# A change to a kernel

A Trainium2 kernel in raw Bass. Each change is traced through the code before it is run; then its result is given, and at the end why.

## The inputs

From the reference program:

~~~python
kernel_name = 'mk_flamingo_gated_d2_seqx_r8_5703f4'
~~~

The reference program's inputs, by name, type and shape:

~~~text
x: float32 [2, 512, 128]
ctx_768: float32 [2, 154, 96]
mask_BxS2_bk0: bool [2, 154]
g_xattn: float32 [2]
g_ffn: float32 [2]
L0_xattn_ln_x_g: float32 [96]
L0_xattn_ln_x_b: float32 [96]
L0_xattn_ln_l_g: float32 [128]
L0_xattn_ln_l_b: float32 [128]
L0_xattn_qn_g: float32 [64]
L0_xattn_kn_g: float32 [64]
L0_xattn_Wq: float32 [128, 128]
L0_xattn_Wkv: float32 [256, 96]
L0_xattn_Wlkv: float32 [256, 128]
L0_xattn_Wo: float32 [128, 128]
L0_xattn_bo: float32 [128]
L0_ffn_Wr: float32 [128, 8]
L0_ffn_Wg: float32 [8, 128, 512]
L0_ffn_Wu: float32 [8, 128, 512]
L0_ffn_Wd: float32 [8, 512, 128]
L1_xattn_wq: float32 [128, 128]
L1_xattn_bq: float32 [128]
L1_xattn_wk: float32 [96, 128]
L1_xattn_bk: float32 [128]
L1_xattn_wv: float32 [96, 128]
L1_xattn_bv: float32 [128]
L1_xattn_wo: float32 [128, 128]
L1_xattn_bo: float32 [128]
L1_ffn_Ws1: float32 [128, 512]
L1_ffn_bs1: float32 [512]
L1_ffn_Ws2: float32 [256, 128]
L1_ffn_bs2: float32 [128]
L1_ffn_We1: float32 [12, 128, 768]
L1_ffn_be1: float32 [12, 768]
L1_ffn_We2: float32 [12, 384, 128]
L1_ffn_be2: float32 [12, 128]
L1_ffn_Wr: float32 [128, 12]
L1_ffn_br: float32 [12]
~~~

## The kernel

This version passes the check below. Parts that the changes do not touch are left out, as marked.

~~~python
from contextlib import ExitStack
import concourse.bass as bass
from concourse import mybir
from concourse.alu_op_type import AluOpType as ALU
ACT = mybir.ActivationFunctionType
AX = mybir.AxisListType
F32 = mybir.dt.float32
F32R = mybir.dt.float32r
U8 = mybir.dt.uint8
I32 = mybir.dt.int32
P = 128
B, S, D = 2, 512, 128
T = B * S // P
TB = S // P
N = B * S
# ... lines 16 to 20 left out
E0, E1 = 8, 12
# ... lines 22 to 28 left out
COLS = 512
class Layer:
    def __init__(self, experts, blocks, function, shared_blocks):
        self.experts, self.blocks, self.function = experts, blocks, function
        self.shared_blocks = shared_blocks
        self.pairs = experts // 2
        self.steps = 4 * blocks
        self.all_experts = experts + (1 if shared_blocks else 0)
    def place(self, s, last):
        if last and s >= self.steps and self.shared_blocks:
            r = s - self.steps
            return 4 + r // self.shared_blocks, r % self.shared_blocks, self.shared_blocks
        return s // self.blocks, s % self.blocks, self.blocks
    def last_steps(self):
        return self.steps + 2 * self.shared_blocks
def flamingo(nc, A, out):
    with ExitStack() as ctx:
# ... lines 46 to 49 left out
        xres = sb("xres", [P, T, D])
        z = sb("z", [P, T, D])
        zT = sb("zT", [P, N])
        ident = sb("ident", [P, P])
        sel = sb("sel", [P, 13, P], F32R)
# ... lines 55 to 57 left out
        half = sb("half", [P, 32])
        stats = sb("stats", [P, T, 6])
        mv = sb("mv", [P, T, 2])
        rstd = sb("rstd", [P, T])
# ... lines 62 to 69 left out
        tg = sb("tg", [P, 4])
# ... lines 71 to 76 left out
        br = sb("br", [P, E1])
        wr0 = sb("wr0", [P, E0])
        wr1 = sb("wr1", [P, E1])
# ... lines 80 to 85 left out
        woT = sb("woT", [P, P])
        w1 = sb("w1", [P, 2, P])
# ... lines 88 to 90 left out
        be2 = sb("be2", [P, P])
# ... lines 92 to 94 left out
        mcol = sb("mcol", [P, 4])
        pad1 = sb("pad1", [P, 1])
        qkv = sb("qkv", [P, T, 3 * P])
# ... lines 98 to 111 left out
        small = sb("small", [P, 16, T * 12])
        comb_st = sb("comb_st", [P, T, P])
        combT = sb("combT", [P, N], F32R)
        comb_w = sb("comb_w", [P, T, 13])
        biases = sb("biases", [P, 2, 6])
        selp = sb("selp", [P, 2, P], F32R)
        selpk = sb("selpk", [P, P], F32R)
        raw = sb("raw", [P, 2, 1536])
# ... lines 120 to 133 stand in the diff
        const_ready, zeroed = sem("const_ready"), sem("zeroed")
        var_ready, rstd_ready, z_ready, zT_psum, zT_ready = (
            sem(n) for n in ("var_ready", "rstd_ready", "z_ready", "zT_psum", "zT_ready"))
# ... lines 137 to 144 left out
        mx_psum, mx_used, zh_ready, zl_ready = (sem(n) for n in ("mx_psum", "mx_used", "zh_ready", "zl_ready"))
# ... lines 146 to 149 left out
        beT_psum, beT_ready, yinit_psum, y_init = (sem(n) for n in ("beT_psum", "beT_ready", "yinit_psum", "y_init"))
        shift_staged, shift_psum, shift_ready = sem("shift_staged"), sem("shift_psum"), sem("shift_ready")
        scores_ready, probs_ready, pv_done = sem("scores_ready"), sem("probs_ready"), sem("pv_done")
        oT_ready, o_psum, res_ready = sem("oT_ready"), sem("o_psum"), sem("res_ready")
        route_psum, gap_ready, e_ready, comb_staged, comb_psum, comb_ready = (
            sem(n) for n in ("route_psum", "gap_ready", "e_ready", "comb_staged", "comb_psum", "comb_ready"))
        y_turned, y_added, out_done = sem("y_turned"), sem("y_added"), sem("out_done")
        ffn_sem = [{n: sem(f"{n}_{i}") for n in (
# ... lines 158 to 160 left out
        LAYERS = [Layer(E0, 4, ACT.Silu, 0), Layer(E1, 3, ACT.Gelu, 2)]
        def bcast(ap, *shape):
            return ap.broadcast_to(list(shape))
        def linked(eng, link):
            count = [0]
            def do(ins, wait=True):
                count[0] += 1
                ins.then_inc(link, 1)
                if wait:
                    eng.wait_ge(link, count[0])
# ... lines 171 to 174 left out
        q_s0 = q_s[:, 0:2048].rearrange("p (h n) -> p h n", h=H0)
        k_a0 = k_a[:, :].rearrange("p (s b h k) -> p s b h k", s=2, b=B, h=H0)
        k_b0 = k_b[:, :].rearrange("p (s b h k) -> p s b h k", s=2, b=B, h=H0)
        v_a0 = v_a[:, 0:2560].rearrange("p (t h c) -> p t h c", h=H0, c=P)
        v_b0 = v_b[:, 0:512].rearrange("p (b h c) -> p b h c", b=B, h=H0)
# ... lines 180 to 182 left out
        k_a1 = k_a[:, 0:4096].rearrange("p (b g j k) -> p b g j k", b=B, g=G1, j=4)
# ... lines 184 to 189 stand in the diff
            x_rows = A["x"].rearrange("b (t p) d -> p (b t) d", p=P)
            sp.dma_start(xres[:, :, :], x_rows).then_inc(x_in, 16)
# ... lines 192 to 194 left out
            for dst, src in (
# ... lines 196 to 199 left out
                sp.dma_start(dst, src).then_inc(w0_in, 16)
            for dst, src in (
# ... lines 202 to 211 left out
                sp.dma_start(dst, src).then_inc(vec_in, 16)
            sp.wait_ge(const_ready, 1)
            for b in range(B):
                sp.dma_start(mcol8[:, b:b + 1], A["mask_BxS2_bk0"][b, 0:P].unsqueeze(1)).then_inc(vec_in, 16)
                for j in range(H0):
                    sp.dma_start(mcol8[64 * j:64 * j + KR, 2 + b:3 + b],
                                 A["mask_BxS2_bk0"][b, P:CK].unsqueeze(1)).then_inc(vec_in, 16)
# ... lines 219 to 311 left out
        def _(pool):
# ... lines 313 to 325 left out
            def power(count, dst, exponents, x=None):
                pool.wait_ge(var_ready, count)
                pool.tensor_tensor(dst, dst if x is None else x, exponents, ALU.pow).then_inc(rstd_ready, 1)
# ... lines 329 to 355 left out
            def ffn(layer, between):
# ... lines 357 to 382 left out
                if layer == 1:
                    pool.wait_ge(beT_ready, 1)
                    pool.wait_ge(ffn_sem[0]["down_done"], LAYERS[0].pairs * LAYERS[0].steps + 2)
# ... lines 386 to 389 left out
                with pool.Fori(0, L.pairs - 1) as k:
                    for b in range(2):
                        used = L.steps * k + (b + 1) * 2 * L.blocks
                        pool.wait_ge(q["hid_ready"], used + 1)
# ... lines 394 to 399 left out
                for b in range(2):
                    used = L.steps * k + (b + 1) * 2 * L.blocks
                    if b == 0 and L.shared_blocks:
                        pool.wait_ge(q["hid_ready"], used + 1)
# ... lines 404 to 409 left out
                if L.shared_blocks:
# ... lines 411 to 417 stand in the diff
                pool.memset(v_a[:, :], 0.0).then_inc(zeroed, 1)
# ... lines 419 to 447 stand in the diff
                    act.wait_ge(q["hid_ready"], g + 2)
                    act.wait_ge(q["down_done"], g + 1)
                    copy(hh[:, s % 2, :], ps[:, 2 + s % 4, :]).then_inc(q["hh_ready"], 1)
                    if j == 0:
                        m, n = 4 * k + u, u % 2
# ... lines 453 to 489 stand in the diff
            copy(wcat[:, :], ps[:, 2, 0:3 * P])
            copy(wkvT[:, :], ps[0:DC, 3, 0:2 * P])
            copy(woT[:, :], ps[:, 3, 2 * P:3 * P]).then_inc(wT_ready, 1)
# ... lines 493 to 506 left out
            for m in range(2):
                act.wait_ge(zT_psum, m + 1)
                act.activation(zT[:, m * COLS:(m + 1) * COLS], ps[:, m, :], ACT.Identity,
                               scale=colv[:, 0:1], bias=colv[:, 1:2]).then_inc(zT_ready, 1)
# ... lines 511 to 514 left out
            for t in range(T):
                act.wait_ge(proj_psum, t + 1)
                copy(qkv[:, t, :], ps[:, t % 4, 0:3 * P]).then_inc(proj_used, 1)
# ... lines 518 to 530 left out
            for i in range(0, 16, 2):
                act.wait_ge(turn_psum, i + 1)
                copy(turned_to0(i), turned_bank0(i)).then_inc(turned_a, 1)
            for m in range(2):
                act.wait_ge(shift_psum, m + 1)
# ... lines 536 to 552 stand in the diff
            for t in range(T + 1):
# ... lines 554 to 556 left out
                if t >= 2:
                    act.wait_ge(q1_full_psum, t - 1)
# ... lines 559 to 594 stand in the diff
                    pe.wait_ge(q["y_used"], m + 1)
                    pe.matmul(ps[:, 6 + n, :], selp[:, b, :], combT[:, n * COLS:(n + 1) * COLS],
                              start=True, stop=True).then_inc(q["c_ready"], 1)
                def down(k, s, last):
                    u, j, blocks = L.place(s, last)
# ... lines 600 to 604 left out
                    pe.wait_ge(q["hl_ready"], g + 3)
                    w = slice((2 * blocks + j) * P, (2 * blocks + j + 1) * P)
                    bank = ps[:, 6 + n, :]
                    pe.matmul(bank, wl[:, b, w], hh[:, s % 2, :], start=(j == 0), stop=False)
                    pe.matmul(bank, wh[:, b, w], hl[:, s % 2, :], start=False, stop=False)
                    pe.matmul(bank, wh[:, b, w], hh[:, s % 2, :], start=False, stop=(j == blocks - 1))\
# ... lines 611 to 636 stand in the diff
                    scores(u, ps[:, u % 4, :]).then_inc(scores_ready, 1)
# ... lines 638 to 670 stand in the diff
                pe.wait_ge(q["y_summed"], units + 2)
                for t in range(T):
                    last = turn(ps[:, t // 4, t % 4 * P:(t % 4 + 1) * P], yT[:, t * P:(t + 1) * P])
# ... lines 674 to 682 left out
            turn(ps[:, 3, 2 * P:3 * P], wo0[:, :]).then_inc(wT_psum, 1)
            pe.wait_ge(ctx_in, 32)
            pe.wait_ge(cz_ready, 4)
            for bank, src in ((4, ctx_z), (5, ctx_rows)):
                for b in range(B):
# ... lines 688 to 694 stand in the diff
                last = pe.matmul(ps[:, 6 + m // 2, m % 2 * 256:m % 2 * 256 + 256], cT[:, m, :], wkvT[:, :],
                                 start=True, stop=True)
            last.then_inc(cproj_psum, 1)
            pe.wait_ge(zT_ready, 2)
# ... lines 699 to 705 left out
            for i in range(16):
                pe.wait_ge(staged, 2 if i < 4 else 3)
                if i >= 8:
                    done = turned_v if i % 2 else turned_a
                    pe.wait_ge(done, (i - 8) // 2 + 1)
# ... lines 711 to 728 left out
            for t in range(T):
                last = turn(ps[:, t // 4, t % 4 * P:(t % 4 + 1) * P], comb_st[:, t, :])
                if t % 4 == 3:
# ... lines 732 to 764 stand in the diff
            turn_result(0)
            pe.wait_ge(w1_in, N_W1)
            turn(ps[:, 7, 0:P], beR[:, :]).then_inc(beT_psum, 1)
# ... lines 768 to 772 left out
            for i in range(4):
                if i == 1:
                    pe.wait_ge(beT_ready, 1)
                for g in range(G1):
# ... lines 777 to 783 stand in the diff
                                 w1[:, 0, :], start=True, stop=True)
# ... lines 785 to 787 left out
            def turn_queries(t, bank, done):
# ... lines 789 to 791 left out
                last.then_inc(done, 1)
# ... lines 793 to 809 left out
            def scores1(u, bank):
# ... lines 811 to 814 left out
            def values1(u, p):
# ... lines 816 to 821 left out
                    v = v_a1[:, b, a, (4 * c + j) * P:(4 * c + j + 1) * P]
# ... lines 823 to 836 stand in the diff
            turn_result(1)
        @block.vector
        def _(dve):
            do = linked(dve, dve_link)
            def statistics(x, st, out_mv, parts):
                for i, (rows, m) in enumerate(parts):
# ... lines 843 to 855 stand in the diff
                dve.wait_ge(gate_ready, 1)
                dve.wait_ge(z_ready, T * (index + 1))
# ... lines 858 to 883 stand in the diff
                def row(i):
                    return small[:, i, 0:T]
                def over(i, n=experts):
# ... lines 887 to 898 stand in the diff
                    do(dve.tensor_tensor(v(3), v(source), over(13 + i), ALU.is_equal))
                    do(dve.tensor_tensor(v(3), v(3), first, ALU.mult))
# ... lines 901 to 904 left out
                dve.tensor_tensor(row(15), row(14), row(13), ALU.subtract).then_inc(gap_ready, 1)
# ... lines 906 to 913 left out
                cols = LAYERS[layer].all_experts
                w = comb_w[:, :, 0:cols]
                do(dve.tensor_tensor(comb_w[:, :, 0:experts], v(9), v(10), ALU.add))
                if cols > experts:
                    do(dve.tensor_copy(comb_w[:, :, experts:cols], tg[:, 3:4].unsqueeze(1).broadcast_to([P, T, 1])))
                do(dve.tensor_copy(comb_st[:, :, 0:cols].bitcast(F32R), w))
                dve.tensor_tensor(comb_st[:, :, LO:LO + cols].bitcast(F32R), w, comb_st[:, :, 0:cols], ALU.subtract)\
# ... lines 921 to 939 stand in the diff
                    dve.wait_ge(q["hh_ready"], g + 1)
                    dve.wait_ge(q["down_done"], g + 1)
                    dve.tensor_tensor(hl[:, s % 2, :], ps[:, 2 + s % 4, :], hh[:, s % 2, :].bitcast(F32),
                                      ALU.subtract).then_inc(q["hl_ready"], 1)
                def weigh(k, u, end):
                    m, n = 4 * k + u, u % 2
                    dve.wait_ge(q["down_done"], L.steps * k + end + 2)
# ... lines 947 to 965 stand in the diff
                    if j == blocks - 1:
                        weigh(k, u, s)
            def add_result(layer):
                for m in range(2):
                    dve.wait_ge(y_turned, 2 * layer + m + 1)
                    part = xres[:, 4 * m:4 * m + 4, :].rearrange("p t d -> p (t d)")
                    dve.tensor_tensor(part, part, ps[:, m, :], ALU.add).then_inc(y_added, 1)
# ... lines 973 to 977 left out
            dve.tensor_scalar(crstd[0:KR, 2:4], cmv[0:KR, 2:4, 1:2].rearrange("p a o -> p (a o)"), LN_EPS, None,
                              ALU.add).then_inc(var_ready, 1)
            dve.wait_ge(rstd_ready, 1)
            for m in range(4):
                rows = slice(0, P if m < 2 else KR)
# ... lines 983 to 989 stand in the diff
            do(dve.tensor_scalar(mcol[:, :], mcol8[:, :], BIG, -BIG, ALU.mult, ALU.add))
            do(dve.tensor_tensor(gqk[:, :], gq[:, :], gk[:, :], ALU.mult))
            do(dve.tensor_scalar(gqk[:, :], gqk[:, :], HD0 ** -0.5, None, ALU.mult))
# ... lines 993 to 997 left out
            dve.tensor_scalar(css[:, :, :], css[:, :, :], 1.0 / HD0, RMS_EPS2, ALU.mult, ALU.max).then_inc(var_ready, 1)
            dve.wait_ge(rstd_ready, 3)
            do(dve.tensor_tensor(ckeys, ckeys, crn[:, :, :].unsqueeze(3).broadcast_to([P, 4, H0, HD0]), ALU.mult))
            dve.wait_ge(zeroed, 5)
            for rows, blocks, heads in ((slice(0, P), slice(0, 2), slice(0, 2)),
                                        (slice(0, 64), slice(2, 4), slice(0, 1)), (slice(64, P), slice(2, 4), slice(1, 2))):
                src = ckeys[rows, blocks, heads, :]
# ... lines 1005 to 1015 left out
            dve.tensor_scalar(ss[:, :, :], ss[:, :, :], 1.0 / HD0, RMS_EPS2, ALU.mult, ALU.max).then_inc(var_ready, 1)
            dve.wait_ge(rstd_ready, 4)
# ... lines 1018 to 1046 left out
            pair = mx[:, :, 0:4].rearrange("p t (h i) -> p t h i", h=H0)
            do(dve.tensor_reduce(small[:, 0, 0:2 * T].rearrange("p (t h) -> p t h", t=T), pair, AX.X, ALU.max))
# ... lines 1049 to 1062 stand in the diff
                dve.wait_ge(kv1_psum, 1)
                do(dve.tensor_tensor(ckv[:, 2 * m:2 * m + 2, :], ps[:, 4 + m, :].rearrange("p (b c) -> p b c", b=B),
                                     b1[:, 1:3, :].rearrange("p a c -> p (a c)").unsqueeze(1).broadcast_to([P, B, 2 * P]),
                                     ALU.add))
            dve.wait_ge(zeroed, 11)
            for rows, blocks, j in [(slice(0, P), slice(0, 2), None)] + \
                    [(slice(32 * j, 32 * j + 32), slice(2, 4), j) for j in range(4)]:
                heads = slice(0, H1) if j is None else slice(j, H1, 4)
                src = ckv[rows, blocks, 0:P].rearrange("p m (h d) -> p m h d", h=H1)[:, :, heads, :]
                dst = st_k1[rows, blocks, heads, :]
# ... lines 1073 to 1082 left out
            for j in range(4):
                rows = slice(32 * j, 32 * j + 32)
                src = ckv[rows, 2:4, P:2 * P].rearrange("p b (g j d) -> p b g j d", g=G1, j=4)[:, :, :, j, :]
# ... lines 1086 to 1088 left out
            for m in range(2):
# ... lines 1090 to 1094 left out
                src = dst.rearrange("p t (h d) -> p t h d", h=H1)
# ... lines 1096 to 1100 left out
            for i in range(4):
                dve.wait_ge(k1_psum, i + 1)
                bank = ps[:, (6, 7, 4, 5)[i], :].rearrange("p (g k) -> p g k", g=G1)
                if i >= 2:
                    dve.tensor_copy(k_b1[:, i - 2, :, :], bank).then_inc(k1_ready, 1)
# ... lines 1106 to 1110 left out
            for t in range(T):
# ... lines 1112 to 1118 left out
                                          [:, :, 0:KR], AX.X, ALU.max).then_inc(mx1_used, 1)
                dve.wait_ge(mx1_used, 5 * t + 5)
# ... lines 1121 to 1130 stand in the diff
_INS = ["x", "ctx_768", "mask_BxS2_bk0", "g_xattn", "g_ffn", "L0_xattn_ln_x_g", "L0_xattn_ln_x_b",
        "L0_xattn_ln_l_g", "L0_xattn_ln_l_b", "L0_xattn_qn_g", "L0_xattn_kn_g", "L0_xattn_Wq", "L0_xattn_Wkv",
# ... lines 1133 to 1150 left out
~~~

## The check

Each version is built for the chip and then run in the instruction-level simulator with its race detector on. The run must end, and the outputs must be finite and agree with the reference within bounds. A version can fail by a data race, a semaphore race, a deadlock, NaN or inf, wrong values, a read of memory that it has not written, or a refusal by the build. The simulator fills memory that was never written with NaN and refuses most reads of bytes that still belong to an earlier tile.

## Change 1, to the kernel above

~~~diff
--- before.py
+++ after.py
@@ -120,14 +120,15 @@
         wh = sb("wh", [P, 2, 1536], F32R)
         wl = sb("wl", [P, 2, 1536], F32R)
         zh, zl = q_s[:, 0:N], q_s[:, N:2 * N]
+        free = qkv[:, :, :].rearrange("p t c -> p (t c)")
         hh = q_s[:, 2 * N:3 * N].rearrange("p (a n) -> p a n", a=2)
         hl = q_s[:, 3 * N:4 * N].rearrange("p (a n) -> p a n", a=2)
-        act_out = qkv[:, :, :].rearrange("p t c -> p (t c)")[:, 0:N].rearrange("p (a n) -> p a n", a=2)
-        yT = qkv[:, :, :].rearrange("p t c -> p (t c)")[:, 2 * N:3 * N]
+        act_out = free[:, 0:N].rearrange("p (a n) -> p a n", a=2)
+        yT = free[:, 2 * N:3 * N]
         oT = zT
         cbs = probs[:, 0:2, :]
         ytmp = probs[:, 2:4, :]
-        rcp = act_out
+        rcp = z[0:64, TB:T, :].rearrange("p t d -> p (t d)")
         ps = ctx.enter_context(nc.psum_tensor("ps", [P, BANKS, COLS], F32))
         dve_link, act_link, pool_link = sem("dve_link"), sem("act_link"), sem("pool_link")
         x_in, ctx_in, w0_in, vec_in, w1_in = (sem(n) for n in ("x_in", "ctx_in", "w0_in", "vec_in", "w1_in"))
@@ -184,6 +185,10 @@
         k_b1 = k_b[:, :].rearrange("p (b g k) -> p b g k", b=B, g=G1)
         v_a1 = v_a[:, :].rearrange("p (b a c) -> p b a c", b=B, a=2)
         v_b1 = v_b[:, :].rearrange("p (b a c) -> p b a c", b=B, a=2)
+        OWN = (5, 7)
+        PROJECT0, TURN0, ROUTE0 = 14, 17, 20
+        PROJECT1, TURN1, ROUTE1 = 25, 31, 35
+        LEAD = 3
         block = ctx.enter_context(nc.Block())
         @block.sync
         def _(sp):
@@ -411,7 +416,8 @@
                     for n in range(2):
                         add_y(4 * k + 4 + n, n)
             def before_layer0():
-                power(5, rstd[:, :], half[:, 0:T])
+                power(5, rstd[:, 0:TB], half[:, 0:TB])
+                power(6, rstd[:, TB:T], half[:, 0:TB])
                 do(pool.memset(yT[:, :], 0.0))
                 pool.sem_inc(ffn_sem[0]["y_summed"], 2)
                 pool.memset(stage[:, :], 0.0).then_inc(zeroed, 1)
@@ -419,29 +425,33 @@
                 pool.memset(v_b[:, :], 0.0).then_inc(zeroed, 1)
                 pool.memset(k_a[:, :].bitcast(F32), 0.0).then_inc(zeroed, 1)
             def before_layer1():
-                power(7, rstd[:, :], half[:, 0:T])
+                power(8, rstd[:, 0:TB], half[:, 0:TB])
+                power(9, rstd[:, TB:T], half[:, 0:TB])
                 pool.wait_ge(y_init, 2)
                 pool.sem_inc(ffn_sem[1]["y_summed"], 2)
             ffn(0, before_layer0)
-            power(6, rstd[:, :], half[:, 0:T])
+            power(7, rstd[:, :], half[:, 0:T])
             ffn(1, before_layer1)
         @block.scalar
         def _(act):
             def copy(dst, src):
                 return act.activation(dst, src, ACT.Copy)
+            def gate(layer, k, s, last):
+                L, q = LAYERS[layer], ffn_sem[layer]
+                u, j, blocks = L.place(s, last)
+                g = L.steps * k + s
+                act.wait_ge(q["g_ready"], g + 1)
+                act.wait_ge(q["hid_ready"], max(g, 1) if isinstance(g, int) else g)
+                bias = 0.0
+                if layer == 1:
+                    act.wait_ge(q["up_split"], 2 * k + u // 2 + 1)
+                    bias = biases[:, (u // 2) % 2, blocks + j:blocks + j + 1]
+                act.activation(act_out[:, s % 2, :], ps[:, s % 2, :], L.function, bias=bias)\
+                    .then_inc(q["act_ready"], 1)
+            def first_gate(layer):
+                gate(layer, 0, 0, False)
             def ffn(layer):
                 L, q = LAYERS[layer], ffn_sem[layer]
-                def gate(k, s, last):
-                    u, j, blocks = L.place(s, last)
-                    g = L.steps * k + s
-                    act.wait_ge(q["g_ready"], g + 1)
-                    act.wait_ge(q["hid_ready"], max(g, 1) if isinstance(g, int) else g)
-                    bias = 0.0
-                    if layer == 1:
-                        act.wait_ge(q["up_split"], 2 * k + u // 2 + 1)
-                        bias = biases[:, (u // 2) % 2, blocks + j:blocks + j + 1]
-                    act.activation(act_out[:, s % 2, :], ps[:, s % 2, :], L.function, bias=bias)\
-                        .then_inc(q["act_ready"], 1)
                 def high(k, s, last):
                     u, j, blocks = L.place(s, last)
                     g = L.steps * k + s
@@ -453,37 +463,37 @@
                         act.wait_ge(q["c_ready"], m + 1)
                         act.wait_ge(q["y_used"], m + 1)
                         copy(cbs[:, n, :], ps[:, 6 + n, :]).then_inc(q["c_copied"], 1)
-                gate(0, 0, False)
                 with act.Fori(0, L.pairs - 1) as k:
                     for s in range(L.steps):
-                        gate(k, s + 1, False)
+                        gate(layer, k, s + 1, False)
                         high(k, s, False)
                 k = L.pairs - 1
                 for s in range(L.last_steps()):
                     if s + 1 < L.last_steps():
-                        gate(k, s + 1, True)
+                        gate(layer, k, s + 1, True)
                     high(k, s, True)
-            def exponentials(units, base, bias_of):
+            def exponentials(units, base, bias_of, between):
                 for u in range(units):
+                    if u in between:
+                        between[u]()
                     act.wait_ge(scores_ready, base + u + 1)
                     if u >= 4:
                         act.wait_ge(pv_done, base + u - 3)
                     act.activation(probs[:, u % 4, :], ps[:, u % 4, :], ACT.Exp, bias=bias_of(u))\
                         .then_inc(probs_ready, 1)
-            def turned_tokens(count, first_bank, parts):
-                for m in range(2):
-                    act.wait_ge(zT_psum, count + m + 1)
-                    cols = slice(m * COLS, (m + 1) * COLS)
-                    copy(zT[:, cols], ps[:, first_bank + m, :]).then_inc(zT_ready, 1)
-                    if parts:
-                        copy(zh[:, cols], ps[:, first_bank + m, :]).then_inc(zh_ready, 1)
+            def turned_tokens(index, m, bank, parts):
+                act.wait_ge(zT_psum, 2 * index + m + 1)
+                cols = slice(m * COLS, (m + 1) * COLS)
+                copy(zT[:, cols], ps[:, bank, :]).then_inc(zT_ready, 1)
+                if parts:
+                    copy(zh[:, cols], ps[:, bank, :]).then_inc(zh_ready, 1)
             def gap_exponential(count):
                 act.wait_ge(gap_ready, count)
                 act.activation(small[:, 15, 0:T], small[:, 15, 0:T], ACT.Exp).then_inc(e_ready, 1)
             def combine_columns(count):
                 for m in range(2):
                     act.wait_ge(comb_psum, count + m + 1)
-                    copy(combT[:, m * COLS:(m + 1) * COLS], ps[:, 5 + m, :]).then_inc(comb_ready, 1)
+                    copy(combT[:, m * COLS:(m + 1) * COLS], ps[:, OWN[m], :]).then_inc(comb_ready, 1)
             act.wait_ge(vec_in, N_VEC)
             act.activation(tg[:, :], gates[:, :], ACT.Tanh).then_inc(gate_ready, 1)
             act.wait_ge(wT_psum, 1)
@@ -536,17 +546,19 @@
                 copy(combT[:, m * COLS:(m + 1) * COLS], ps[:, m, :]).then_inc(shift_ready, 1)
             def bias0(u):
                 b, r = divmod(u, 11)
-                if r == 10:
+                if r == 0:
                     return mcol[:, 2 + b:3 + b]
-                return mcol[:, b:b + 1] if r % 5 == 0 else 0.0
-            exponentials(22, 0, bias0)
-            turned_tokens(2, 2, True)
+                return mcol[:, b:b + 1] if r % 5 == 1 else 0.0
+            exponentials(22, 0, bias0, {TURN0 + 2: lambda: turned_tokens(1, 0, OWN[0], True)})
+            first_gate(0)
+            turned_tokens(1, 1, OWN[1], True)
             gap_exponential(1)
             combine_columns(0)
             ffn(0)
             act.wait_ge(beT_psum, 1)
             copy(beT[:, :], ps[:, 7, 0:76]).then_inc(beT_ready, 1)
-            turned_tokens(4, 0, False)
+            for m in range(2):
+                turned_tokens(2, m, m, False)
             def queries(done, t):
                 copy(q_s1[:, :, t * P:(t + 1) * P], ps[:, 6 if done is q1_turned else 7, :]
                      .rearrange("p (g k) -> p g k", g=G1)).then_inc(done, 1)
@@ -559,36 +571,42 @@
                     queries(q1_full, t - 2)
             act.wait_ge(q1_full_psum, T)
             queries(q1_full, T - 1)
-            exponentials(40, 22, lambda u: pad1[:, :] if u % 5 == 4 else 0.0)
-            turned_tokens(6, 2, True)
+            exponentials(40, 22, lambda u: pad1[:, :] if u % 5 == 4 else 0.0,
+                         {TURN1 + 2: lambda: turned_tokens(3, 0, OWN[0], True)})
+            first_gate(1)
+            turned_tokens(3, 1, OWN[1], True)
             gap_exponential(2)
             combine_columns(2)
             for m in range(2):
                 act.wait_ge(yinit_psum, m + 1)
-                copy(yT[:, m * COLS:(m + 1) * COLS], ps[:, (4, 7)[m], :]).then_inc(y_init, 1)
+                copy(yT[:, m * COLS:(m + 1) * COLS], ps[:, OWN[m], :]).then_inc(y_init, 1)
             ffn(1)
         @block.tensor
         def _(pe):
             def turn(dst, src, rows=P):
                 return pe.transpose(dst, src, ident[0:rows, 0:rows])
+            def up(layer, k, s, last):
+                L, q = LAYERS[layer], ffn_sem[layer]
+                u, j, blocks = L.place(s, last)
+                g = L.steps * k + s
+                e, b, n = 2 * k + u // 2, (u // 2) % 2, u % 2
+                if j == 0 and n == 0:
+                    pe.wait_ge(q["up_split"], e + 1)
+                if not isinstance(g, int) or g >= 2:
+                    pe.wait_ge(q["act_ready"], g - 1)
+                    pe.wait_ge(q["hl_ready"], g - 1)
+                cols = slice(n * COLS, (n + 1) * COLS)
+                for bank, at, done in ((s % 2, layer, "g_ready"), (2 + s % 4, 1 - layer, "u_ready")):
+                    w = slice((at * blocks + j) * P, (at * blocks + j + 1) * P)
+                    pe.matmul(ps[:, bank, :], wl[:, b, w], zh[:, cols], start=True, stop=False)
+                    pe.matmul(ps[:, bank, :], wh[:, b, w], zl[:, cols], start=False, stop=False)
+                    pe.matmul(ps[:, bank, :], wh[:, b, w], zh[:, cols], start=False, stop=True)\
+                        .then_inc(q[done], 1)
+            def first_ups(layer):
+                for s in range(LEAD):
+                    up(layer, 0, s, False)
             def ffn(layer):
                 L, q = LAYERS[layer], ffn_sem[layer]
-                def up(k, s, last):
-                    u, j, blocks = L.place(s, last)
-                    g = L.steps * k + s
-                    e, b, n = 2 * k + u // 2, (u // 2) % 2, u % 2
-                    if j == 0 and n == 0:
-                        pe.wait_ge(q["up_split"], e + 1)
-                    if not isinstance(g, int) or g >= 2:
-                        pe.wait_ge(q["act_ready"], g - 1)
-                        pe.wait_ge(q["hl_ready"], g - 1)
-                    cols = slice(n * COLS, (n + 1) * COLS)
-                    for bank, at, done in ((s % 2, layer, "g_ready"), (2 + s % 4, 1 - layer, "u_ready")):
-                        w = slice((at * blocks + j) * P, (at * blocks + j + 1) * P)
-                        pe.matmul(ps[:, bank, :], wl[:, b, w], zh[:, cols], start=True, stop=False)
-                        pe.matmul(ps[:, bank, :], wh[:, b, w], zl[:, cols], start=False, stop=False)
-                        pe.matmul(ps[:, bank, :], wh[:, b, w], zh[:, cols], start=False, stop=True)\
-                            .then_inc(q[done], 1)
                 def spread(m, e, b, n):
                     if n == 0:
                         pe.wait_ge(q["w_split"], e + 1)
@@ -611,26 +629,22 @@
                         .then_inc(q["down_done"], 1)
                     if j == blocks - 1 and not (last and s + 1 == L.last_steps()):
                         spread(m + 1, 2 * k + (u + 1) // 2, ((u + 1) // 2) % 2, (u + 1) % 2)
-                LEAD = 3
-                for s in range(LEAD):
-                    up(0, s, False)
                 spread(0, 0, 0, 0)
                 with pe.Fori(0, L.pairs - 1) as k:
                     for s in range(L.steps):
-                        up(k, s + LEAD, False)
+                        up(layer, k, s + LEAD, False)
                         down(k, s, False)
                 k = L.pairs - 1
                 for s in range(L.last_steps()):
                     if s + LEAD < L.last_steps():
-                        up(k, s + LEAD, True)
+                        up(layer, k, s + LEAD, True)
                     down(k, s, True)
-            def turn_tokens(index, first_bank):
-                for t in range(T):
+            def turn_tokens(index, m, bank):
+                for t in range(TB * m, TB * m + TB):
                     pe.wait_ge(z_ready, T * index + t + 1)
-                    last = turn(ps[:, first_bank + t // 4, t % 4 * P:(t % 4 + 1) * P], z[:, t, :])
-                    if t % 4 == 3:
-                        last.then_inc(zT_psum, 1)
-            def attend(units, base, scores, values):
+                    last = turn(ps[:, bank, t % TB * P:(t % TB + 1) * P], z[:, t, :])
+                last.then_inc(zT_psum, 1)
+            def attend(units, base, scores, values, between):
                 def score(u):
                     if u >= 4:
                         pe.wait_ge(probs_ready, base + u - 3)
@@ -638,33 +652,38 @@
                 score(0)
                 score(1)
                 for u in range(units):
+                    if u in between:
+                        between[u]()
                     if u + 2 < units:
                         score(u + 2)
                     pe.wait_ge(probs_ready, base + u + 1)
                     values(u, probs[:, u % 4, :]).then_inc(pv_done, 1)
-            def project_out(layer, w):
-                for t in range(T):
-                    if t % 4 == 0:
-                        pe.wait_ge(oT_ready, 4 * layer + 2 * (t // 4) + 2)
-                    last = pe.matmul(ps[:, t // 4, t % 4 * P:(t % 4 + 1) * P], oT[:, t * P:(t + 1) * P], w,
+            def project_out(layer, m, w):
+                pe.wait_ge(oT_ready, 4 * layer + 2 * m + 2)
+                for t in range(TB * m, TB * m + TB):
+                    last = pe.matmul(ps[:, OWN[m], t % TB * P:(t % TB + 1) * P], oT[:, t * P:(t + 1) * P], w,
                                      start=True, stop=True)
-                    if t % 4 == 3:
-                        last.then_inc(o_psum, 1)
-            def route(layer, w, experts):
-                pe.wait_ge(zT_ready, 4 + 4 * layer)
-                for t in range(T):
-                    last = pe.matmul(ps[:, 4, t * 16:t * 16 + experts], zT[:, t * P:(t + 1) * P], w,
+                last.then_inc(o_psum, 1)
+            def turn_attended(layer, m):
+                pe.wait_ge(res_ready, 2 * layer + m + 1)
+                turn_tokens(2 * layer + 1, m, OWN[m])
+            def route(layer, m, w, experts):
+                pe.wait_ge(zT_ready, 4 * layer + 2 + m + 1)
+                for t in range(TB * m, TB * m + TB):
+                    last = pe.matmul(ps[:, OWN[m] - 1, t * 16:t * 16 + experts], zT[:, t * P:(t + 1) * P], w,
                                      start=True, stop=True)
                 last.then_inc(route_psum, 1)
             def turn_combine(layer):
                 pe.wait_ge(comb_staged, layer + 1)
                 for t in range(T):
-                    last = turn(ps[:, 5 + t // 4, t % 4 * P:(t % 4 + 1) * P], comb_st[:, t, :])
-                    if t % 4 == 3:
+                    last = turn(ps[:, OWN[t // TB], t % TB * P:(t % TB + 1) * P], comb_st[:, t, :])
+                    if t % TB == TB - 1:
                         last.then_inc(comb_psum, 1)
+            def wait_parts(layer, m):
+                pe.wait_ge(zh_ready, 2 * layer + m + 1)
+                pe.wait_ge(zl_ready, 2 * layer + m + 1)
             def before_experts(layer):
-                pe.wait_ge(zh_ready, 2 * layer + 2)
-                pe.wait_ge(zl_ready, 2 * layer + 2)
+                wait_parts(layer, 1)
                 pe.wait_ge(comb_ready, 2 * layer + 2)
             def turn_result(layer):
                 q, units = ffn_sem[layer], 2 * LAYERS[layer].all_experts
@@ -688,7 +707,8 @@
                     turn(ps[0:DC, bank, b * P:(b + 1) * P], src[:, b, :])
                     last = turn(ps[0:DC, bank, 2 * P + 32 * b:2 * P + 32 * b + KR], src[0:KR, 2 + b, :], KR)
             last.then_inc(cT_psum, 1)
-            turn_tokens(0, 0)
+            for m in range(2):
+                turn_tokens(0, m, m)
             pe.wait_ge(wT_ready, 1)
             pe.wait_ge(cT_ready, 1)
             for m in range(4):
@@ -732,33 +752,34 @@
                     last.then_inc(shift_psum, 1)
             def scores0(u, bank):
                 b, r = divmod(u, 11)
-                heads = (0, 1) if r == 10 else (r // 5,)
+                h, block = divmod(r - 1, 5)
                 n = slice(b * COLS, (b + 1) * COLS)
-                for i, h in enumerate(heads):
+                for i, h in enumerate((0, 1) if r == 0 else (h,)):
                     for part in range(2):
-                        k = k_b0[:, part, b, h, :] if r == 10 else k_a0[:, part, b, h, r % 5 * P:(r % 5 + 1) * P]
-                        last = pe.matmul(bank, k, q_s0[:, h, n], start=(i == 0 and part == 0), stop=False)
-                if r == 10:
-                    last = pe.matmul(bank, selpk[:, :], combT[:, n], start=False, stop=True)
-                else:
-                    last = pe.matmul(bank, sel[:, heads[0], :], combT[:, n], start=False, stop=True)
-                return last
+                        k = k_b0[:, part, b, h, :] if r == 0 else k_a0[:, part, b, h, block * P:(block + 1) * P]
+                        pe.matmul(bank, k, q_s0[:, h, n], start=(i == 0 and part == 0), stop=False)
+                return pe.matmul(bank, selpk[:, :] if r == 0 else sel[:, h, :], combT[:, n], start=False, stop=True)
             def values0(u, p):
                 b, r = divmod(u, 11)
-                if r < 10:
-                    return pe.matmul(ps[:, 4 + 2 * b + r // 5, :], v_a0[:, 5 * b + r % 5, r // 5, :], p,
-                                     start=(r % 5 == 0), stop=False, skip_group_check=True)
+                if r > 0:
+                    h, block = divmod(r - 1, 5)
+                    return pe.matmul(ps[:, 4 + 2 * b + h, :], v_a0[:, 5 * b + block, h, :], p,
+                                     start=False, stop=(block == 4), skip_group_check=True)
                 for h in range(H0):
-                    last = pe.matmul(ps[:, 4 + 2 * b + h, :], v_b0[:, b, h, :], p, start=False, stop=True,
+                    last = pe.matmul(ps[:, 4 + 2 * b + h, :], v_b0[:, b, h, :], p, start=True, stop=False,
                                      skip_group_check=True)
                 return last
             pe.wait_ge(const_ready, 4)
             pe.wait_ge(shift_ready, 2)
             pe.wait_ge(kv_ready, 2)
-            attend(22, 0, scores0, values0)
-            project_out(0, woT[:, :])
-            turn_tokens(1, 2)
-            route(0, wr0[:, :], E0)
+            attend(22, 0, scores0, values0,
+                   {PROJECT0: lambda: project_out(0, 0, woT[:, :]), TURN0: lambda: turn_attended(0, 0),
+                    ROUTE0: lambda: route(0, 0, wr0[:, :], E0)})
+            wait_parts(0, 0)
+            first_ups(0)
+            project_out(0, 1, woT[:, :])
+            turn_attended(0, 1)
+            route(0, 1, wr0[:, :], E0)
             turn_combine(0)
             before_experts(0)
             ffn(0)
@@ -777,7 +798,8 @@
                     last = turn(ps[:, (6, 7, 4, 5)[i], g * P:(g + 1) * P],
                                 st_k1[:, i, 4 * g:4 * g + 4, :].rearrange("p h c -> p (h c)"))
                 last.then_inc(k1_psum, 1)
-            turn_tokens(2, 0)
+            for m in range(2):
+                turn_tokens(2, m, m)
             pe.wait_ge(zT_ready, 6)
             for t in range(T):
                 last = pe.matmul(ps[:, 2 + t // 4, t % 4 * P:(t % 4 + 1) * P], zT[:, t * P:(t + 1) * P],
@@ -823,14 +845,18 @@
                 return pe.matmul(ps[:, 4 + 2 * b + a, :], v, p, start=(c == 0 and j == 0), stop=(c == 1 and j == 4))
             pe.wait_ge(q1_full, T)
             pe.wait_ge(mx1_used, 5 * T)
-            attend(40, 22, scores1, values1)
-            project_out(1, w1[:, 1, :])
-            turn_tokens(3, 2)
-            route(1, wr1[:, :], E1)
+            attend(40, 22, scores1, values1,
+                   {PROJECT1: lambda: project_out(1, 0, w1[:, 1, :]), TURN1: lambda: turn_attended(1, 0),
+                    ROUTE1: lambda: route(1, 0, wr1[:, :], E1)})
+            wait_parts(1, 0)
+            first_ups(1)
+            project_out(1, 1, w1[:, 1, :])
+            turn_attended(1, 1)
+            route(1, 1, wr1[:, :], E1)
             turn_combine(1)
             before_experts(1)
             for m in range(2):
-                pe.matmul(ps[:, (4, 7)[m], :], be2[:, :], combT[:, m * COLS:(m + 1) * COLS].bitcast(F32),
+                pe.matmul(ps[:, OWN[m], :], be2[:, :], combT[:, m * COLS:(m + 1) * COLS].bitcast(F32),
                           start=True, stop=True).then_inc(yinit_psum, 1)
             pe.wait_ge(y_init, 2)
             ffn(1)
@@ -843,13 +869,15 @@
                     do(dve.bn_stats(st[0:rows, m, :], x[0:rows, m, :]), i == len(parts) - 1)
                 for i, (rows, m) in enumerate(parts):
                     do(dve.bn_aggr(out_mv[0:rows, m, :], st[0:rows, m, :]), i == len(parts) - 1)
-            def normalize(index, twice=False):
-                statistics(xres, stats, mv, [(P, t) for t in range(T)])
-                var = mv[:, :, 1:2].rearrange("p t o -> p (t o)")
+            def variance(tiles, twice=False):
+                statistics(xres, stats, mv, [(P, t) for t in tiles])
+                part = slice(tiles[0], tiles[-1] + 1)
+                var = mv[:, part, 1:2].rearrange("p t o -> p (t o)")
                 a, c = (1 + LN_EPS, LN_EPS * LN_EPS) if twice else (1.0, LN_EPS)
-                dve.tensor_scalar(rstd[:, :], var, a, c, ALU.mult, ALU.add).then_inc(var_ready, 1)
-                dve.wait_ge(rstd_ready, (2, 5, 6, 7)[index])
-                for t in range(T):
+                dve.tensor_scalar(rstd[:, part], var, a, c, ALU.mult, ALU.add).then_inc(var_ready, 1)
+            def scale_tokens(tiles, count):
+                dve.wait_ge(rstd_ready, count)
+                for t in tiles:
                     dve.tensor_scalar(z[:, t, :], xres[:, t, :], mv[:, t, 0:1], rstd[:, t:t + 1],
                                       ALU.subtract, ALU.mult).then_inc(z_ready, 1)
             def add_bias(index, bias):
@@ -858,26 +886,63 @@
                 do(dve.scalar_tensor_tensor(out=xres[:, :, :], in0=bias.unsqueeze(1).broadcast_to([P, T, D]),
                                             scalar=tg[:, index // 2:index // 2 + 1], in1=xres[:, :, :],
                                             op0=ALU.mult, op1=ALU.add))
-            def divide_by_sums(layer, units):
-                for b in range(B):
-                    dve.wait_ge(pv_done, 22 * layer + units * (b + 1))
-                    for i in range(2):
-                        bank = ps[:, 4 + 2 * b + i, :]
-                        do(dve.reciprocal(rcp[0:64, i, :], bank[64:P, :]))
-                        dve.tensor_tensor(oT[64 * i:64 * i + 64, b * COLS:(b + 1) * COLS], bank[0:64, :],
-                                          rcp[0:64, i, :], ALU.mult).then_inc(oT_ready, 1)
-            def add_attention(layer):
-                for m in range(2):
-                    dve.wait_ge(o_psum, 2 * layer + m + 1)
-                    part = xres[:, 4 * m:4 * m + 4, :].rearrange("p t d -> p (t d)")
-                    do(dve.scalar_tensor_tensor(out=part, in0=ps[:, m, :], scalar=tg[:, layer:layer + 1],
-                                                in1=part, op0=ALU.mult, op1=ALU.add))
-            def low_tokens(layer):
-                for m in range(2):
-                    dve.wait_ge(zh_ready, 2 * layer + m + 1)
-                    cols = slice(m * COLS, (m + 1) * COLS)
-                    dve.tensor_tensor(zl[:, cols], ps[:, 2 + m, :], zh[:, cols].bitcast(F32), ALU.subtract)\
-                        .then_inc(zl_ready, 1)
+            def divide_by_sums(layer, b, i):
+                dve.wait_ge(pv_done, (11 * b + (6, 11)[i], 22 + 20 * b + 10 * (i + 1))[layer])
+                bank = ps[:, 4 + 2 * b + i, :]
+                do(dve.reciprocal(rcp, bank[64:P, :]))
+                dve.tensor_tensor(oT[64 * i:64 * i + 64, b * COLS:(b + 1) * COLS], bank[0:64, :],
+                                  rcp, ALU.mult).then_inc(oT_ready, 1)
+            def add_attention(layer, m):
+                dve.wait_ge(o_psum, 2 * layer + m + 1)
+                part = xres[:, 4 * m:4 * m + 4, :].rearrange("p t d -> p (t d)")
+                dve.scalar_tensor_tensor(out=part, in0=ps[:, OWN[m], :], scalar=tg[:, layer:layer + 1],
+                                         in1=part, op0=ALU.mult, op1=ALU.add).then_inc(res_ready, 1)
+                dve.wait_ge(res_ready, 2 * layer + m + 1)
+            def low_tokens(layer, m):
+                dve.wait_ge(zh_ready, 2 * layer + m + 1)
+                cols = slice(m * COLS, (m + 1) * COLS)
+                dve.tensor_tensor(zl[:, cols], ps[:, OWN[m], :], zh[:, cols].bitcast(F32), ALU.subtract)\
+                    .then_inc(zl_ready, 1)
+            def logits(layer, m, experts):
+                dve.wait_ge(route_psum, 2 * layer + m + 1)
+                tiles = slice(TB * m, TB * m + TB)
+                src = ps[:, OWN[m] - 1, 0:T * 16].rearrange("p (t e) -> p t e", t=T)[:, tiles, 0:experts]
+                dst = small[:, 0, 0:T * experts].rearrange("p (t e) -> p t e", t=T)[:, tiles, :]
+                if layer == 0:
+                    do(dve.tensor_copy(dst, src))
+                else:
+                    do(dve.tensor_tensor(dst, src, br[:, :].unsqueeze(1).broadcast_to([P, TB, experts]), ALU.add))
+            def multiply(layer, k, s, last):
+                bank = ps[:, 2 + s % 4, :]
+                L, q = LAYERS[layer], ffn_sem[layer]
+                u, j, blocks = L.place(s, last)
+                g = L.steps * k + s
+                dve.wait_ge(q["act_ready"], g + 1)
+                dve.wait_ge(q["u_ready"], g + 1)
+                if layer == 0:
+                    ins = dve.tensor_tensor(bank, bank, act_out[:, s % 2, :], ALU.mult)
+                else:
+                    ins = dve.scalar_tensor_tensor(
+                        out=bank, in0=bank, scalar=biases[:, (u // 2) % 2, j:j + 1],
+                        in1=act_out[:, s % 2, :], op0=ALU.add, op1=ALU.mult)
+                ins.then_inc(q["hid_ready"], 1)
+            def attended(layer, experts, count):
+                for i in range(2):
+                    divide_by_sums(layer, 0, i)
+                add_attention(layer, 0)
+                variance(range(0, TB))
+                scale_tokens(range(0, TB), count)
+                logits(layer, 0, experts)
+                low_tokens(layer, 0)
+                for i in range(2):
+                    divide_by_sums(layer, 1, i)
+                multiply(layer, 0, 0, False)
+                add_attention(layer, 1)
+                variance(range(TB, T))
+                multiply(layer, 0, 1, False)
+                scale_tokens(range(TB, T), count + 1)
+                low_tokens(layer, 1)
+                logits(layer, 1, experts)
             def choose(layer, experts):
                 def v(i, n=experts):
                     return small[:, i, 0:T * n].rearrange("p (t e) -> p t e", t=T)
@@ -887,12 +952,7 @@
                     return small[:, i, 0:T].unsqueeze(2).broadcast_to([P, T, n])
                 first = rev[:, 0:experts].unsqueeze(1).broadcast_to([P, T, experts])
                 dve.wait_ge(const_ready, 7)
-                dve.wait_ge(route_psum, layer + 1)
-                logits = ps[:, 4, 0:T * 16].rearrange("p (t e) -> p t e", t=T)[:, :, 0:experts]
-                if layer == 0:
-                    do(dve.tensor_copy(v(0), logits))
-                else:
-                    do(dve.tensor_tensor(v(0), logits, br[:, :].unsqueeze(1).broadcast_to([P, T, experts]), ALU.add))
+                if layer == 1:
                     do(dve.tensor_scalar(v(0), v(0), 1.0 / TAU, None, ALU.mult))
                 for i, source in ((0, 0), (1, 5)):
                     do(dve.tensor_reduce(row(13 + i), v(source), AX.X, ALU.max))
@@ -921,19 +981,6 @@
                     .then_inc(comb_staged, 1)
             def ffn(layer):
                 L, q = LAYERS[layer], ffn_sem[layer]
-                def multiply(k, s, last):
-                    bank = ps[:, 2 + s % 4, :]
-                    u, j, blocks = L.place(s, last)
-                    g = L.steps * k + s
-                    dve.wait_ge(q["act_ready"], g + 1)
-                    dve.wait_ge(q["u_ready"], g + 1)
-                    if layer == 0:
-                        ins = dve.tensor_tensor(bank, bank, act_out[:, s % 2, :], ALU.mult)
-                    else:
-                        ins = dve.scalar_tensor_tensor(
-                            out=bank, in0=bank, scalar=biases[:, (u // 2) % 2, j:j + 1],
-                            in1=act_out[:, s % 2, :], op0=ALU.add, op1=ALU.mult)
-                    ins.then_inc(q["hid_ready"], 1)
                 def low(k, s):
                     g = L.steps * k + s
                     dve.wait_ge(q["hid_ready"], g + 2)
@@ -947,19 +994,17 @@
                     dve.wait_ge(q["c_copied"], m + 3)
                     dve.wait_ge(q["y_summed"], m + 1)
                     dve.tensor_tensor(ytmp[:, n, :], ps[:, 6 + n, :], cbs[:, n, :], ALU.mult).then_inc(q["y_used"], 1)
-                multiply(0, 0, False)
-                multiply(0, 1, False)
                 low(0, 0)
                 with dve.Fori(0, L.pairs - 1) as k:
                     for s in range(1, L.steps + 1):
-                        multiply(k, s + 1, False)
+                        multiply(layer, k, s + 1, False)
                         low(k, s)
                         if s % L.blocks == 0:
                             weigh(k, s // L.blocks - 1, s)
                 k, total = L.pairs - 1, L.last_steps()
                 for s in range(1, total + 1):
                     if s + 1 < total:
-                        multiply(k, s + 1, True)
+                        multiply(layer, k, s + 1, True)
                     if s < total:
                         low(k, s)
                     u, j, blocks = L.place(s - 1, True)
@@ -983,7 +1028,8 @@
                 dve.tensor_scalar(ctx_z[rows, m, :], ctx_rows[rows, m, :], cmv[rows, m, 0:1], crstd[rows, m:m + 1],
                                   ALU.subtract, ALU.mult).then_inc(cz_ready, 1)
             dve.wait_ge(x_in, 16)
-            normalize(0, twice=True)
+            variance(range(T), twice=True)
+            scale_tokens(range(T), 2)
             dve.wait_ge(vec_in, N_VEC)
             add_bias(0, bo0[:, :])
             do(dve.tensor_scalar(maskB[:, :, :].rearrange("p b k -> p (b k)"), mask8[:, :], BIG, -BIG, ALU.mult, ALU.add))
@@ -1049,14 +1095,12 @@
             dve.wait_ge(zeroed, 1)
             dve.tensor_scalar(comb_st[:, :, 0:2].bitcast(F32R), small[:, 0, 0:2 * T].rearrange("p (t h) -> p t h", t=T),
                               -1.0, None, ALU.mult).then_inc(shift_staged, 1)
-            divide_by_sums(0, 11)
-            add_attention(0)
-            normalize(1)
-            low_tokens(0)
+            attended(0, E0, 5)
             choose(0, E0)
             ffn(0)
             add_result(0)
-            normalize(2)
+            variance(range(T))
+            scale_tokens(range(T), 7)
             dve.wait_ge(w1_in, N_W1)
             add_bias(2, b1[:, 3, :])
             for m in range(2):
@@ -1121,10 +1165,7 @@
                 do(dve.tensor_tensor(small[:, t % 2, 0:H1], mx[:, t, 0:H1], mx[:, t, H1:2 * H1], ALU.max))
                 dve.tensor_scalar(st_q1[:, t, :, 24:25].rearrange("p h o -> p (h o)").bitcast(F32R),
                                   small[:, t % 2, 0:H1], -1.0, None, ALU.mult).then_inc(shift1_staged, 1)
-            divide_by_sums(1, 20)
-            add_attention(1)
-            normalize(3)
-            low_tokens(1)
+            attended(1, E1, 8)
             choose(1, E1)
             ffn(1)
             add_result(1)
~~~

### Trace

1. The diff, in order.
 - Aliases: `free` names the flat `qkv`. `act_out` and `yT` keep their bytes. `rcp` moves from `act_out` to `z[0:64, TB:T, :]`.
 - Constants: OWN = (5, 7), the insertion points PROJECT/TURN/ROUTE, LEAD = 3.
 - Pool: rstd powers are split in halves, with counts 5, 6, 8, 9; the whole one between them now has count 7.
 - Scalar: `gate` is hoisted and `first_gate` is called before the second half of the tokens. `exponentials` gets `between`. `turned_tokens` goes by halves, and banks 5 and 7 are read.
 - Tensor: `up` is hoisted and `first_ups` is called before `project_out(.,1)`. `attend` gets `between`. Projection, turning and routing go by halves in banks 5, 7 and 4, 6. The packed block of layer 0 moves to r == 0.
 - Vector: `attended` interleaves both halves with `multiply` of steps 0 and 1, and the two `multiply` calls leave `ffn`.

2. `rcp` has 64 rows by 4*128 = 512 columns, the shape of `bank[64:P, :]`. Tiles 4..7 of `z` were last read by `turn_tokens(0, 1, 1)` or `turn_tokens(2, 1, 1)` on the tensor queue, ahead of the matmuls that raise `pv_done`. Within one half, `reciprocal` of i = 1 overwrites `rcp` right after the multiply of i = 0 read it, and no wait covers that multiply. Is this a write after an unfinished read? The Trainium skill says the next Vector op does not start until the pipe empties, except that an op which is not held may start earlier. This pair alternates start quadrants: `reciprocal` reads PSUM from partition 64 and the multiply from partition 0, so their PSUM start quadrants differ. By the skill's held model the later one starts only when the earlier has finished. The hardware hazard closes there; how the race detector treats it is not shown.

3. The reordered layer 0 units: u = 0 is r = 0, writes banks 4 and 5 with `start=True`, and then u = 1..5 accumulate in bank 4 (h = 0) and u = 6..10 in bank 5 (h = 1). `divide_by_sums(0, 0, 0)` waits for `pv_done` 6, which is u = 0..5, and i = 1 waits for 11. For b = 1 the counts are 17 and 22. In layer 1 they are 32, 42, 52, 62, against base 22 and 20 units per b. `bias0` has the packed bias at r == 0 and the mask bias at r = 1 and 6, which are block 0 of each head. These agree.

4. The first half in layer 0. `project_out(0, 0)` at u = 14 waits for `oT_ready` 2, after both reads of banks 4 and 5, and writes bank 5. `add_attention` reads it and raises `res_ready` to 1. `turn_attended(0, 0)` waits for that and for `z_ready` 9..12, and then turns into bank 5. The scalar engine at u = 19 waits for `zT_psum` 3. The tensor engine reaches `between[17]` needing `probs_ready` only through unit 16, so unit 19's callback cannot be what it waits for. `route` at u = 20 waits for `zT_ready` 3, raised by the callback before the scalar engine's unit 19. The scores of unit 19 were issued at u = 17, so no cycle lies there.

5. `first_ups(0)`: steps 0, 1, 2 use gate banks 0, 1, 0 and up banks 2, 3, 4, all with u = 0 and n = 0, hence columns 0..511 of `zh` and `zl`. `wait_parts(0, 0)` covers both. Step 2 runs
   `pe.wait_ge(q["act_ready"], g - 1)` and `pe.wait_ge(q["hl_ready"], g - 1)`, both 1.
   Does `hl_ready` 1 depend on `low(0, 0)`, which comes much later? `down` waits for `hl_ready` g + 3 for step g although each `low` adds one, so the passing code has a seed of 2. The seed's line is left out, but the printed count fixes it. That wait is met. `act_ready` 1 comes from `first_gate(0)`.
   Bank 4 was read by `logits(0, 0)`, issued on the vector queue before `low_tokens(0, 0)`, whose `zl_ready` the tensor engine awaited. `logits` waits on its own link, so bank 4 is free.

6. The second half on the vector queue, in issue order after `divide_by_sums(layer, 1, i)`:
   `multiply(layer, 0, 0, False)`: g = 0, waits for `act_ready` 1 and `u_ready` 1.
   `add_attention(layer, 1)`: waits for `o_psum` 2.
   `variance(range(TB, T))`: raises `var_ready`.
   `multiply(layer, 0, 1, False)`: g = 1, waits for `act_ready` 2 and `u_ready` 2.
   `scale_tokens(range(TB, T), count + 1)`: raises `z_ready` for tiles 4..7.
   The first `multiply` is met by `first_gate`. `o_psum` 2 follows `first_ups`, whose only wait on this phase is `act_ready` 1, so `project_out(0, 1)` is reached.

7. Who raises `act_ready` to 2 before `scale_tokens`? The only printed increment is at the end of `gate`. The scalar queue after the exponentials is
   `first_gate(0)`, `turned_tokens(1, 1, OWN[1], True)`, `gap_exponential(1)`, `combine_columns(0)`, `ffn(0)`.
   `first_gate` is `gate(layer, 0, 0, False)`, one step only. Step 1 is `gate(layer, k, s + 1, False)` with k = 0, s = 0 inside `ffn(0)`.
   Before it, `turned_tokens(1, 1, ...)` runs `act.wait_ge(zT_psum, 2 * index + m + 1)` = 4.
   `zT_psum` 4 comes from `turn_attended(0, 1)`, which waits for `z_ready`, `T * index + t + 1` = 8 + 4 + 1 = 13 for t = 4.
   At this time `z_ready` is 8 from the first normalization plus 4 from the first half, so 12. The 13th is in `scale_tokens(range(TB, T), 6)`, behind `multiply(0, 0, 1, False)` in the same vector stream.
   The cycle: vector waits for `act_ready` 2 (scalar `ffn`); scalar waits for `zT_psum` 4 (tensor); tensor waits for `z_ready` 13 (vector).

8. Could `act_ready` carry a seed, as `hl_ready` does? `multiply` of step g waits for g + 1 and reads what `gate` of step g wrote; gates up to step g give exactly g + 1. `up` of step g waits for g - 1, exactly the gate of step g - 2 that frees bank s % 2. With a seed of one, the passing kernel would read `act_out` before it was written. The count is therefore unseeded, and step 1's gate is the only source of value 2.

9. Does the old order avoid this? There `normalize(1)` and `low_tokens` came wholly before `multiply(0, 1, False)`, and the scalar queue could reach its `ffn` first. The new placement puts the multiply of step 1 ahead of the work that the scalar queue needs.

10. Remaining places. `route(., 1)` writes bank 6 after its last divide read. `turn_combine` reuses banks 5 and 7 after `comb_staged`, which follows both `low_tokens`. Layer 1 has the same cycle, with `act_ready` 2 against `zT_psum` 8, but it is never reached. Whether the pool's `up_split` precedes its `between` call is in lines left out; the cycle does not depend on it.

11. Weighing. The reuse of `rcp` is a doubt only, and the held rule closes it on the chip. The cycle of step 7 holds on every schedule, since all three waits sit in fixed queue order. The forecast is that layer 0 stops in `attended`, with vector, scalar and tensor engines waiting on each other.

Verdict before the run: it deadlocks (chance of passing: 3 in 100).

### Result

The version failed with a data race.

~~~text
RaceCondition: Single-core race (core 0)
WRITE(z) without proper synchronization with prior op READ(z) which is DVE instruction #135, but this WRITE is only synchronized with DVE instructions through #134.
Prior Instruction I-3497 : DVE TensorTensor wait:S[dve_link]>=82 out=[dt.float32@zT_set:[[1024, 64], [1, 512]]] in=[dt.float32@ps_set+2048:[[4096, 64], [1, 512]], dt.float32@z_set+512:[[1024, 64], [1, 512]]] op=AluOpType.mult  update:S[oT_ready]++1
Current Instruction I-3499 : DVE Reciprocal wait:S[pv_done]>=11 out=[dt.float32@z_set+512:[[1024, 64], [1, 512]]] in=[dt.float32@ps_set+264704:[[4096, 64], [1, 512]]]  update:S[dve_link]++1
~~~

## Trying a fix

Step 2 asked about this pair but took it as closed. Prior I-3497, the i = 0 multiply, reads z_set+512 and raises only `oT_ready`; its own wait is `dve_link` 82. Current I-3499, the i = 1 `reciprocal`, overwrites those bytes after waiting only for `pv_done` 11, so it is synchronized through DVE #134, not #135. The unindexed `rcp` set this off: the old one kept separate halves for i. A repair must wait for each multiply's own `oT_ready` count, 4 * layer + 2 * b + i + 1; inside `divide_by_sums` that covers all eight calls. Step 7's cycle still stands behind it in both layers. Step 1's gate follows `choose` through `gap_ready`, so its multiply belongs at the start of the vector `ffn`.

~~~diff
--- before.py
+++ after.py
@@ -893,4 +893,5 @@
                 dve.tensor_tensor(oT[64 * i:64 * i + 64, b * COLS:(b + 1) * COLS], bank[0:64, :],
                                   rcp, ALU.mult).then_inc(oT_ready, 1)
+                dve.wait_ge(oT_ready, 4 * layer + 2 * b + i + 1)
             def add_attention(layer, m):
                 dve.wait_ge(o_psum, 2 * layer + m + 1)
@@ -940,5 +941,4 @@
                 add_attention(layer, 1)
                 variance(range(TB, T))
-                multiply(layer, 0, 1, False)
                 scale_tokens(range(TB, T), count + 1)
                 low_tokens(layer, 1)
@@ -995,4 +995,5 @@
                     dve.wait_ge(q["y_summed"], m + 1)
                     dve.tensor_tensor(ytmp[:, n, :], ps[:, 6 + n, :], cbs[:, n, :], ALU.mult).then_inc(q["y_used"], 1)
+                multiply(layer, 0, 1, False)
                 low(0, 0)
                 with dve.Fori(0, L.pairs - 1) as k:
~~~

The new wait orders each read of `rcp` before its next write, with counts 1 to 4 and 5 to 8. The moved multiply waits for `act_ready` 2 only after `choose` has released the scalar queue; bank 3 and the second half of `act_out` stay untouched meanwhile. Step 0's multiply stays early. The main risk is in left-out pool lines: `up_split` and the seeds must precede `between`, or `first_ups` stalls. Another race hidden by the first is possible but less likely. Chance of passing: 80 in 100.

The patched version passed the check.

The run confirms the pair of edits together; neither was run alone, step 7's cycle was never reached unpatched, and the patched version was not run on a chip. The wait gives the order that the check asks for in the reuse of `rcp`; by the held model that step 2 cites, the chip already holds the reported `reciprocal`. "A repair must wait for each multiply's own `oT_ready` count" is too strict. For i = 1, `add_attention` waits for an `o_psum` count that the tensor engine raises only after its own wait for both multiplies of that half, so that read is covered without the new wait. Separate slots for i, as before the change, would also have kept the reported pair apart. The moved line takes back the early place that the change gave to step 1's multiply; its gate stayed in the scalar `ffn`, so it could not have run there. "up_split and the seeds must precede `between`" guesses at left-out lines and is too wide: `before_layer0` itself adds the `y_summed` seed.

## Why change 1 failed

The rule comes from the message: vector program order alone does not order a read with a later write of the same bytes; a wait or an explicit drain must cover the reader. Before the change two slots gave that. Before a slot was rewritten, the reciprocal of the other slot, issued after the old reader, had been awaited.

The Trainium skill's Vector page (VectorE: DVE Perf Modes) has a held model, with no vendor document behind it, by which only the checker objects (not run on a chip).

The trace in hindsight. Step 2 had the exact pair, "no wait covers that multiply", and closed it by the chip's held rule, adding that "how the race detector treats it is not shown". Step 11 then called it "a doubt only". The check includes that detector, and the printed code showed its habit: `do`, built by `linked`, by default waits for the vector instruction it issues. The pair also stands in the first half, ahead of the `multiply` calls, so it is met first.

The cycle of step 7 follows from the printed waits but was not reached in the failing run, so its hang is not run. The patched version lacks it: the multiply of step 1 follows `choose`, so nothing ahead of `scale_tokens` waits for `act_ready` 2.

No step tested `zh` and `zl` written over `q_s0` during attention. That closes: the first-half writes cover only columns of b = 0, whose scores end with unit 10 in layer 0. In layer 1 they end with unit 19, ahead of the callback at unit 33, though the line that defines `q_s1` is left out.

To carry over. When a change folds alternating scratch slots into one, look for a wait that covers the last reader before each overwrite, even on the same Vector queue. A chip rule that holds the second instruction does not settle what the race detector accepts.
